# A change to a kernel

A Trainium2 kernel in Tile. Each change is traced through the code before it is run; then its result is given, and at the end why.

## The inputs

The reference program's inputs, by name, type and shape:

~~~text
x: float32 [64, 32, 256]
ctx_1024: float32 [64, 257, 256]
L0_xattn_Wq: float32 [256, 256]
L0_xattn_bq: float32 [256]
L0_xattn_Wk: float32 [256, 256]
L0_xattn_bk: float32 [256]
L0_xattn_Wv: float32 [256, 256]
L0_xattn_bv: float32 [256]
L0_xattn_Wo: float32 [256, 256]
L0_xattn_bo: float32 [256]
L0_attn_Wqkv: float32 [256, 768]
L0_attn_bqkv: float32 [768]
L0_attn_Wout: float32 [256, 256]
L0_attn_bout: float32 [256]
L0_attn_Wgate: float32 [256, 256]
L0_attn_bgate: float32 [256]
L0_attn_pos_bias: float32 [40, 16]
L0_ffn_w_gate: float32 [768, 256]
L0_ffn_w_up: float32 [768, 256]
L0_ffn_w_down: float32 [256, 768]
L1_xattn_Wq: float32 [256, 256]
L1_xattn_bq: float32 [256]
L1_xattn_Wk: float32 [256, 256]
L1_xattn_bk: float32 [256]
L1_xattn_Wv: float32 [256, 256]
L1_xattn_bv: float32 [256]
L1_xattn_Wo: float32 [256, 256]
L1_xattn_bo: float32 [256]
L1_attn_Wqkv: float32 [256, 768]
L1_attn_bqkv: float32 [768]
L1_attn_W1p: float32 [256, 64]
L1_attn_W2p: float32 [256, 64]
L1_attn_plucker_scale: float32 [16]
L1_attn_Wout: float32 [256, 256]
L1_attn_bout: float32 [256]
L1_ffn_w1_w: float32 [1024, 256]
L1_ffn_w1_s: float32 [1024]
L1_ffn_w2_w: float32 [1024, 256]
L1_ffn_w2_s: float32 [1024]
L1_ffn_h1_w: float32 [1024, 1024]
L1_ffn_h1_s: float32 [1024]
L1_ffn_h2_w: float32 [1024, 1024]
L1_ffn_h2_s: float32 [1024]
L1_ffn_w3_w: float32 [256, 1024]
L1_ffn_w3_s: float32 [256]
~~~

## The kernel

This version passes the check below. Parts that the changes do not touch are left out, as marked.

~~~python
from contextlib import ExitStack
import numpy as np
import concourse.bass as bass
import concourse.tile as tile
from concourse import bass_isa, mybir
from concourse._compat import with_exitstack
from concourse.masks import make_identity
F32 = mybir.dt.float32
F32R = mybir.dt.float32r
I32 = mybir.dt.int32
I16 = mybir.dt.int16
AF = mybir.ActivationFunctionType
ALU = mybir.AluOpType
AX = mybir.AxisListType
PSUM = bass.MemoryType.PSUM
B, L, D, S = 64, 32, 256, 257
H, HD = 16, 16
NT = B * L
P = 128
NTILE = NT // P
NST = NTILE // 4
ST = 4 * P
# ... lines 23 to 29 left out
_COLS = {}
# ... lines 31 to 45 left out
def bc(ap, axis, n):
    a = ap.unsqueeze(axis)
    shape = list(a.shape)
    shape[axis] = n
    return a.to_broadcast(shape)
@with_exitstack
def tile_perceiver(ctx: ExitStack, tc: tile.TileContext, d: dict, out: bass.AP):
    nc = tc.nc
    const = ctx.enter_context(tc.tile_pool(name="const", bufs=1))
    small = ctx.enter_context(tc.tile_pool(name="small", bufs=3))
    ps = {}
    def psum_plan(stack, **bufs):
        ps.clear()
        for tag, n in bufs.items():
            ps[tag] = stack.enter_context(
                tc.tile_pool(name=f"ps_{tag}", bufs=n, space=PSUM, reuse_waits="tile")
            )
    def bank(tag):
        tag = tag if tag in ps else "mm"
        return ps[tag].tile([P, 512], F32, tag=tag, name=tag)
# ... lines 66 to 89 left out
    ident = const.tile([P, P], F32, tag="ident", name="ident")
# ... lines 91 to 113 left out
    mask0 = bc(causal, 1, 32)
    h4 = const.tile([P, 4], F32, tag="h4", name="h4")
    nc.vector.tensor_tensor(h4, h8[:, 0:4], h8[:, 4:8], ALU.add)
    bias_of_head = {}
    for _b in ("x0_bk", "a0_bk", "a1_bk"):
        bh = const.tile([P, 2, 4], F32, tag=f"bh_{_b}", name=f"bh_{_b}")
        c0 = _COLS[_b][0]
        nc.vector.tensor_tensor(bh, bc(cols[:, c0 : c0 + 2], 2, 4), bc(h4, 1, 2), ALU.mult)
        bias_of_head[_b] = bh
# ... lines 123 to 129 left out
    def ln_stats(t0, n, tag):
        st6 = small.tile([P, n, 6], F32, tag=f"st6{tag}", name="st6", bufs=1)
        mv = small.tile([P, n, 2], F32, tag=f"mv{tag}", name="mv", bufs=2)
        for i in range(n):
            nc.vector.bn_stats(st6[:, i, :], x[:, t0 + i, :])
            nc.vector.bn_aggr(mv[:, i, :], st6[:, i, :])
        rstd = small.tile([P, n], F32, tag=f"rstd{tag}", name="rstd", bufs=2)
        nc.gpsimd.tensor_tensor(rstd, mv[:, :, 1], eps.to_broadcast([P, n]), ALU.add)
        nc.gpsimd.tensor_tensor(rstd, rstd, mhalf.to_broadcast([P, n]), ALU.pow)
        return mv, rstd
    def ln_transposed(pool, t0, stats, i0, dst):
        mv, rstd = stats
        xns = []
        for i in range(4):
            xn = pool.tile([P, D], F32, tag="xn", name="xn", bufs=3)
            nc.vector.tensor_scalar(
                xn, x[:, t0 + i, :], mv[:, i0 + i, 0:1], rstd[:, i0 + i : i0 + i + 1],
                ALU.subtract, ALU.mult,
            )
            xns.append(xn)
        for k in range(2):
            pt = bank("tr" if "tr" in ps else "mm")
            for i in range(4):
                nc.tensor.transpose(
                    pt[:, i * P : (i + 1) * P], xns[i][:, k * P : (k + 1) * P], ident
                )
            nc.scalar.copy(dst[:, k, :], pt)
    def proj_T(w, c0, src, i):
        pm = mm_bank(i)
        for k in range(2):
            nc.tensor.matmul(
                pm, lhsT=w[:, k, c0 : c0 + P], rhs=src[:, k, :], start=(k == 0), stop=(k == 1)
            )
        return pm
    def proj_qk(pool, w, c0, src, bias, tag):
        o = pool.tile([P, 2, ST], F32, tag=tag, name=tag, bufs=2)
        for m in range(2):
            pm = proj_T(w, c0 + m * P, src, m)
            nc.scalar.activation(o[:, m, :], pm, AF.Identity, bias=col(bias, m))
        return o
    def row2(pool, name):
        r2 = pool.tile([P, 2, D], F32, tag=f"r_{name}", name="row2", bufs=1)
        nc.gpsimd.tensor_copy(r2, bc(row(name), 1, 2))
        return r2
    def proj_v(w, c0, src, r2, vz):
        pm = bank("mm")
        for i in range(2):
            for k in range(2):
                nc.tensor.matmul(
                    pm[:, i * D : (i + 1) * D],
                    lhsT=src[:, k, i * P : (i + 1) * P],
                    rhs=w[:, k, c0 : c0 + D],
                    start=(k == 0), stop=(k == 1),
                )
        nc.vector.tensor_tensor(
            vz.rearrange("p i q c e -> p (i q) c e")[:, :, 0:3:2, :],
            pm.rearrange("p (q c e) -> p q c e", c=2, e=HD),
            r2.rearrange("p i (q c e) -> p (i q) c e", c=2, e=HD),
# ... lines 188 to 194 stand in the diff
                lT, jb = extra
                for b in range(4):
                    at = i * P + b * L
                    for r in range(2):
                        rs = slice(64 * r, 64 * r + 64)
                        nc.tensor.matmul(
                            sc[b * L : (b + 1) * L, r, c0 : c0 + 256],
                            lhsT=lT[rs, at : at + L],
                            rhs=jb[rs, 4 * i + b].rearrange("p h s -> p (h s)"),
                            start=True, stop=False,
                        )
            for m in range(2):
                for b in range(4):
                    at = i * P + b * L
                    for r in range(2):
                        rs = slice(64 * r, 64 * r + 64)
                        nc.tensor.matmul(
                            sc[b * L : (b + 1) * L, r, c0 + m * P : c0 + (m + 1) * P],
                            lhsT=qT[rs, m, at : at + L],
                            rhs=kb[rs, m, 4 * i + b].rearrange("p h s -> p (h s)"),
                            start=extra is None, stop=extra is None or m == 1,
                        )
        return sc
    def pair_exp(pool, sc, mask):
        sm = pool.tile([P, 32, L], F32, tag="sm", name="sm", bufs=2)
        nc.vector.tensor_tensor(
            sm, sc.rearrange("p r (x s) -> p (r x) s", s=L), mask, ALU.add
        )
        mx = small.tile([P, 32], F32, tag="mx", name="mx")
        nc.vector.tensor_reduce(mx, sm, AX.X, ALU.max)
        nc.vector.tensor_tensor(sm, sm, bc(mx, 2, L), ALU.subtract)
# ... lines 226 to 249 stand in the diff
                    for j in range(4):
                        h8 = 2 * j + h2
                        nc.tensor.matmul(
                            po[32 * j : 32 * j + 32, i2 * 256 + m * P : i2 * 256 + (m + 1) * P],
                            lhsT=vz[:, i2, 4 * m + j, h2 : h2 + 2, :].rearrange("p c e -> p (c e)"),
                            rhs=pb[:, (h8 // 4) * 16 + i2 * 8 + m * 4 + h8 % 4].rearrange(
                                "p b l -> p (b l)"
                            ),
                            start=(h2 == 0), stop=(h2 == 1),
                        )
        oT = pool.tile([P, 2, 2, P], F32, tag="oT2", name="oT2", bufs=2)
        if gate is None:
            nc.scalar.copy(oT, po.rearrange("p (i m n) -> p i m n", i=2, m=2))
        else:
            nc.vector.tensor_tensor(
                oT, po.rearrange("p (i m n) -> p i m n", i=2, m=2),
# ... lines 266 to 273 stand in the diff
                    py[:, i2 * D : (i2 + 1) * D], lhsT=oT[:, i2, m, :], rhs=w[:, m, :],
                    start=(m == 0), stop=(m == 1),
                )
        xs = x[:, 2 * n : 2 * n + 2, :]
        nc.vector.tensor_tensor(xs, py.rearrange("p (i e) -> p i e", i=2), xs, ALU.add)
    def absmax(dst, src):
        nc.vector.tensor_reduce(dst, src, AX.X, ALU.max, apply_absolute_value=True)
    def normalized(pool, n, stats):
        mv, rstd = stats
        xns = []
        for i in range(2):
            xn = pool.tile([P, D], F32, tag="xn", name="xn", bufs=4)
            nc.vector.tensor_scalar(
                xn, x[:, 2 * n + i, :], mv[:, i, 0:1], rstd[:, i : i + 1],
                ALU.subtract, ALU.mult,
            )
            xns.append(xn)
        return xns
    def transposed(xns, dst, mx=None):
        pt = bank("mm")
        for k in range(2):
            for i in range(2):
                nc.tensor.transpose(
                    pt[:, k * 2 * P + i * P : k * 2 * P + (i + 1) * P],
                    xns[i][:, k * P : (k + 1) * P], ident,
                )
        nc.scalar.copy(dst, pt.rearrange("p (k n) -> p k n", k=2))
        if mx is not None:
            absmax(mx, pt)
    def norm_T(pool, n, dst, mx=None):
        transposed(normalized(pool, n, ln_stats(2 * n, 2, "pr")), dst, mx)
    def proj2(w, c0, src):
        pm = bank("mm")
        for m in range(2):
            for k in range(2):
                nc.tensor.matmul(
                    pm[:, m * 2 * P : (m + 1) * 2 * P],
                    lhsT=w[:, k, c0 + m * P : c0 + (m + 1) * P], rhs=src[:, k, :],
                    start=(k == 0), stop=(k == 1),
                )
        return pm.rearrange("p (m n) -> p m n", m=2)
    def queries2(pool, w, c0, src, bias):
        return queries_from(pool, proj2(w, c0, src), bias)
    def queries_from(pool, pm, bias):
        q = pool.tile([P, 2, 2 * P], F32, tag="qT", name="qT", bufs=2)
        for m in range(2):
            nc.scalar.activation(q[:, m, :], pm[:, m], AF.Identity, bias=col(bias, m))
        return q
    def keys2(pool, w, c0, src, bias):
        pm = proj2(w, c0, src)
        kb = pool.tile([P, 2, 8, 4, L], F32, tag="kb", name="kb", bufs=2)
        bh = bias_of_head[bias]
        for m in range(2):
            for h in range(4):
                nc.scalar.activation(
                    kb[:, m, :, h, :], pm[:, m].rearrange("p (b l) -> p b l", l=L),
                    AF.Identity, bias=bh[:, m, h : h + 1], scale=h4[:, h : h + 1],
                )
        return kb
    def add_row2(n, name):
        xs = x[:, 2 * n : 2 * n + 2, :]
        nc.gpsimd.tensor_tensor(xs, xs, bc(row(name), 1, 2), ALU.add)
    def attend2(pool, n, qT, kb, vz, mask, w, gate=None):
        pe = pair_exp(pool, pair_scores(qT, kb), mask)
        yield
        pb = pair_spread(pool, pair_weights(pool, pe))
        yield
        oT = pair_sums(pool, pb, vz, gate)
        yield
        pair_out(n, oT, w)
    j_lines = const.tile([P, P], F32, tag="j_lines", name="j_lines")
    own_head = const.tile([P, 8], F32, tag="own_head", name="own_head")
    def lines_matrices(pool):
        last = pool.tile([96, 6], F32, tag="last6", name="last6")
# ... lines 348 to 366 left out
        pm = bank("mm")
# ... lines 368 to 375 left out
        pm = bank("mm")
        nc.tensor.matmul(pm[:, :P], lhsT=to, rhs=half, start=True, stop=True)
        nc.vector.tensor_copy(j_lines, pm[:, :P])
    def inverse_root(pool, y, v):
        shape = list(v.shape)
        bits = pool.tile(shape, I32, tag="ir_b", name="ir_b")
        nc.vector.tensor_scalar(bits, v.bitcast(I32), 1, None, ALU.arith_shift_right)
        nc.vector.tensor_scalar(
            y.bitcast(I32), bits, -1.0, float(0x5F3759DF), ALU.mult, ALU.add
        )
        t = pool.tile(shape, F32, tag="ir_t", name="ir_t")
        h = pool.tile(shape, F32, tag="ir_h", name="ir_h")
        nc.vector.tensor_scalar(h, v, -0.5, None, ALU.mult)
        for _ in range(3):
            nc.vector.tensor_tensor(t, y, y, ALU.mult)
            nc.vector.tensor_tensor(t, t, h, ALU.mult)
            nc.vector.scalar_tensor_tensor(y, t, 1.5, y, ALU.add, ALU.mult)
    def value_tiles(pool, n):
        vzs = []
        for i in range(n):
            vz = pool.tile([P, 2, 8, 3, HD], F32, tag=f"vz{i}", name=f"vz{i}", bufs=1)
            nc.gpsimd.memset(vz, 0.0)
            vzs.append(vz)
        i = 0
        while True:
            yield vzs[i % n]
            i += 1
# ... lines 403 to 410 left out
    def dequantize(pool):
        for name, dst, no, ni in (
            ("f0_gt", wgtT, F0, D), ("f0_up", wupT, F0, D), ("f0_dn", wdnT, D, F0),
        ):
# ... lines 415 to 432 left out
            for n0 in range(0, len(blocks), 4):
                yield
                pt = bank("mm")
# ... lines 436 to 440 left out
    with (
        ExitStack() as psx,
        tc.tile_pool(name="w_l0", bufs=1) as wp,
        tc.tile_pool(name="l0", bufs=1) as pool,
    ):
        psum_plan(psx, mm=3, o=1, sc2=2)
        NP2 = NTILE // 2
# ... lines 448 to 469 left out
        vzs = value_tiles(pool, 4)
# ... lines 471 to 473 left out
        def pair_x0(n):
            xT = pool.tile([P, 2, 2 * P], F32, tag="xT", name="xT", bufs=2)
            norm_T(pool, n, xT)
            add_row2(n, "x0_bo")
            vz = next(vzs)
            cs = cTs[n]
            proj_v(x0_wv, 0, cs, r2_x0, vz)
            qT = queries2(pool, x0_wq, 0, xT, "x0_bq")
            kb = keys2(pool, x0_wk, 0, cs, "x0_bk")
# ... lines 483 to 485 left out
        def pair_a0(n):
            xT = pool.tile([P, 2, 2 * P], F32, tag="xT", name="xT", bufs=2)
            norm_T(pool, n, xT)
            add_row2(n, "a0_bo")
            vz = next(vzs)
            proj_v(a0_wqkv, 2 * D, xT, r2_a0, vz)
            qT = queries2(pool, a0_wqkv, 0, xT, "a0_bq")
            gate = pool.tile([P, 2, 2 * P], F32, tag="gate", name="gate", bufs=4)
# ... lines 494 to 499 left out
            kb = keys2(pool, a0_wqkv, D, xT, "a0_bk")
# ... lines 501 to 523 left out
        for _ in dequantizing:
            pass
    w_l1 = upto_f1.enter_context(tc.tile_pool(name="w_l1", bufs=1, reuse_waits="tile"))
# ... lines 527 to 530 left out
    a1_wqkv = load_w(w_l1, "a1_wqkv", 3 * D)
    a1_wp = load_w(w_l1, "a1_wp", P)
    a1_wo = load_w(w_l1, "a1_wo", D)
# ... lines 534 to 539 left out
    wck_pool = checkp.enter_context(tc.tile_pool(name="wck", bufs=1, side="right", reuse_waits="tile"))
# ... lines 541 to 558 left out
    psum_plan(ps4, pp=3, o=2)
    magic = const.tile([P, 1], F32, tag="magic", name="magic")
    nc.gpsimd.memset(magic, MAGIC)
    def wide():
        return ps["pp"].tile([P, 2, ST], F32, tag="pp", name="pp")
    def low(t):
        return t.bitcast(I16).rearrange("p (n two) -> p n two", two=2)[:, :, 0]
    with tc.tile_pool(name="f0", bufs=1, reuse_waits="tile") as pool:
# ... lines 567 to 580 left out
        xT = f0_xT
# ... lines 582 to 604 left out
        for c in range(NC):
            project(wgtT, g, c, mx)
            next(checking, None)
            next(checking, None)
        for _ in checking:
# ... lines 610 to 614 left out
        for c in range(NC):
            project(wupT, u, c, mxu)
            gm = chunk(g, c)
            nc.scalar.activation(gm, gm, AF.Identity, bias=magic, scale=rg)
            sig = pool.tile([P, 1024], F32, tag="sig", name="sig", bufs=3)
            nc.scalar.activation(sig, low(gm), AF.Sigmoid, scale=sg)
            nc.vector.tensor_scalar(sig, sig, 192.0, 192.0 + 65535.0 / 65536.0, ALU.add, ALU.min)
            nc.vector.scalar_tensor_tensor(gm, sig, 192.0, low(gm), ALU.subtract, ALU.mult)
# ... lines 623 to 626 left out
        for c in range(NC):
            gm, um = chunk(g, c), chunk(u, c)
            nc.scalar.activation(um, um, AF.Identity, bias=magic, scale=ru)
            nc.scalar.activation(gm, gm, AF.Identity, bias=magic, scale=rh)
# ... lines 631 to 635 left out
        for n in range(NST):
            for m3 in range(2):
                um = u[:, 3 * m3 : 3 * m3 + 3, n * ST : (n + 1) * ST]
                if n == 0:
                    nc.vector.tensor_scalar(um, um, ro, MAGIC, ALU.mult, ALU.add)
                else:
                    nc.scalar.activation(um, um, AF.Identity, bias=magic, scale=ro)
                nc.vector.tensor_scalar(um, um, MAGIC, None, ALU.subtract)
            for t in range(4 * n, 4 * n + 4, 2):
                po = bank("o")
                for i in range(2):
                    for m in range(NF):
                        nc.tensor.matmul(
                            po[:, i * D : (i + 1) * D],
                            lhsT=u[:, m, (t + i) * P : (t + i + 1) * P], rhs=wdnT[:, m, :],
                            start=(m == 0), stop=(m == NF - 1),
                        )
                xs = x[:, t : t + 2, :].rearrange("p t e -> p (t e)")
                nc.vector.scalar_tensor_tensor(xs, po, so, xs, ALU.mult, ALU.add)
    upto_x1.close()
    ps4.close()
    ps4 = ExitStack()
# ... lines 658 to 663 stand in the diff
    ):
        bv2 = pool.tile([P, 2, D], F32, tag="bv2", name="bv2")
        nc.gpsimd.tensor_copy(bv2, bc(row("x1_bv"), 1, 2))
        h2m = pool.tile([P, 2], F32, tag="h2m", name="h2m")
        nc.vector.tensor_reduce(h2m, h8.rearrange("p (r h) -> p h r", h=2), AX.X, ALU.add)
        h2one = pool.tile([P, 2], F32, tag="h2one", name="h2one")
        nc.vector.tensor_scalar(h2one, h2m, 4.0, None, ALU.mult)
        cts = {}
        def load_ctx(b2):
            if b2 < B // 2:
                cts[b2] = pool.tile([P, 2, 2, S], F32, tag="ct", name="ct", bufs=3)
                for k in range(2):
                    nc.sync.dma_start(cts[b2][:, k], ctx_v[:, k, 2 * b2 : 2 * b2 + 2, :])
        last_v = dram.tile([B, D], F32, tag="last_v", name="last_v")
        def last_values():
            pm = bank("mm")
            for k in range(2):
                nc.tensor.matmul(
                    pm[:B, :D], lhsT=last_c[:, k, :], rhs=x1_wv[:, k, :],
                    start=(k == 0), stop=(k == 1),
                )
            v = pool.tile([B, D], F32, tag="v_last", name="v_last")
            nc.vector.tensor_tensor(v, pm[:B, :D], row("x1_bv")[:B], ALU.add)
            nc.sync.dma_start(last_v, v)
        bs = [{} for _ in range(B)]
        ts = [{} for _ in range(NTILE)]
        qTs = {}
        def spread2(t):
            i = t % 2
            qb = pool.tile([P, 2, 4, 2, L], F32, tag="qb", name="qb", bufs=2)
            for m in range(2):
                nc.vector.tensor_tensor(
                    qb[:, m],
                    bc(qTs[t // 2][:, m, i * P : (i + 1) * P].rearrange("p (b l) -> p b l", b=4), 2, 2),
                    bc(bc(h2m, 1, 4), 3, L),
# ... lines 699 to 701 left out
        def stats_of(n):
            qTs[n] = ln_stats(2 * n, 2, "pr")
        def normalize(n):
            qTs[n] = normalized(pool, n, qTs[n])
            add_row2(n, "x1_bo")
        def inputs(n):
            xT = pool.tile([P, 2, 2 * P], F32, tag="xT", name="xT", bufs=1)
            transposed(qTs[n], xT)
            qTs[n] = xT
        def queries(n):
            qTs[n] = queries2(pool, x1_wq, 0, qTs[n], "x1_bq")
        def keys_m(b, m):
            w = bs[b]
            if m == 0:
                w["kb"] = pool.tile([P, 2, S], F32, tag="kb", name="kb", bufs=2)
# ... lines 717 to 736 left out
        def scores(b):
            w = bs[b]
            qb, kb = ts[b // 4]["qb"], w["kb"]
            sc = ps["s4"].tile([P, 4, 512], F32, tag="s4", name="s4")
            for m in range(2):
                for r in range(4):
                    rs = slice(32 * r, 32 * r + 32)
                    nc.tensor.matmul(
                        sc[64 * m : 64 * m + 64, r, :S],
                        lhsT=qb[rs, m, b % 4].rearrange("p h l -> p (h l)"),
                        rhs=kb[rs, m, :],
                        start=True, stop=True,
                    )
            nm = small.tile([P, 4], F32, tag="nm", name="nm", bufs=3)
            nc.vector.tensor_reduce(nm, sc[:, :, :S], AX.X, ALU.max, negate=True)
            w.update(sc=sc, nm=nm)
            w["pe"] = pool.tile([P, 4, S], F32, tag="pe", name="pe", bufs=2)
            w["sums"] = small.tile([P, 4], F32, tag="sums4", name="sums", bufs=3)
# ... lines 755 to 778 left out
        def turn(b):
            pe = bs[b]["pe"]
            pT = pool.tile([P, 2, 4, P], F32, tag="pT", name="pT", bufs=1)
            for c in range(2):
                pt = bank("mm")
# ... lines 784 to 793 left out
        def weigh(b):
# ... lines 795 to 797 left out
            po, vb, pT = ts[t]["po"], bs[b]["vb"], bs[b]["pT"]
# ... lines 799 to 807 left out
        def last_row(t):
            vx = pool.tile([P, D], F32, tag="vx", name="vx", bufs=2)
            for j in range(4):
                nc.sync.dma_start(
                    vx[j * L : (j + 1) * L, :], last_v[4 * t + j, :].partition_broadcast(L)
                )
            ts[t]["vx"] = vx
        def close_sums(t):
            w = ts[t]
            w["tmp"] = pool.tile([P, H, HD], F32, tag="tmpx", name="tmpx", bufs=1)
            nc.gpsimd.tensor_tensor(
                w["tmp"], w["vx"].rearrange("p (h e) -> p h e", e=HD), bc(w["px"], 2, HD), ALU.mult
            )
            pv = w["po"].rearrange("p (b m h l) -> p m h b l", b=4, m=2, h=2)
            w["o1"] = pool.tile([P, 2, 4, L], F32, tag="o1", name="o1", bufs=1)
            for m in range(2):
                nc.scalar.activation(w["o1"][:, m], pv[:, m, 0], AF.Copy, scale=h2one[:, 0:1])
            for m in range(2):
                nc.vector.scalar_tensor_tensor(
                    w["o1"][:, m], pv[:, m, 1], h2one[:, 1:2], w["o1"][:, m], ALU.mult, ALU.add
                )
        def close_turn(t):
            w = ts[t]
            pt = bank("mm")
            for k in range(2):
                nc.tensor.transpose(
                    pt[:, k * P : (k + 1) * P],
                    w["tmp"].rearrange("p h e -> p (h e)")[:, k * P : (k + 1) * P],
                    ident,
                )
            w["oT"] = pool.tile([P, 2, P], F32, tag="oT", name="oT", bufs=1)
            nc.vector.tensor_tensor(
                w["oT"], pt[:, : 2 * P].rearrange("p (k n) -> p k n", k=2),
                w["o1"].rearrange("p m b l -> p m (b l)"), ALU.add,
            )
        def close_out(t):
            py = bank("mm")
            for k in range(2):
                nc.tensor.matmul(
                    py[:, :D], lhsT=ts[t]["oT"][:, k, :], rhs=x1_wo[:, k, :],
                    start=(k == 0), stop=(k == 1),
                )
            nc.vector.tensor_tensor(x[:, t, :], py[:, :D], x[:, t, :], ALU.add)
# ... lines 851 to 856 left out
            return f1_first[name][:, k, :], w
        for b2 in range(3):
            load_ctx(b2)
        stats_of(0)
        normalize(0)
        inputs(0)
        queries(0)
        spread2(0)
        keys_m(0, 0)
# ... lines 866 to 880 stand in the diff
                if f + 1 < B:
                    keys_m(f + 1, 0)
                    keys_m(f + 1, 1)
                    if f % 2 == 1:
                        load_ctx((f + 5) // 2)
                if f < B:
                    exps(f, 1, 4)
                    if f % 4 == 1:
                        last_row(f // 4)
                if 0 <= f - 1 < B:
                    weights(f - 1)
                if f + 1 < B:
# ... lines 893 to 901 stand in the diff
                        stats_of(n1)
                    elif f % 8 == 3:
                        normalize(n1)
                    elif f % 8 == 4:
                        inputs(n1)
                    elif f % 8 == 5:
                        queries(n1)
                if f % 4 == 2 and f // 4 + 1 < NTILE:
                    spread2(f // 4 + 1)
                if f % 12 == 7 and f < 48:
# ... lines 912 to 1055 stand in the diff
    nc.gpsimd.partition_all_reduce(lost2, lost1, P, bass_isa.ReduceOp.max)
    flag = small.tile([P, 1], I32, tag="flag", name="flag", bufs=1)
    nc.vector.tensor_scalar(flag, lost2, 0.0, None, ALU.is_gt)
    upto_f1.close()
    general = nc.values_load(flag[0:1, 0:1], min_val=0, max_val=1)
    def add_out(pool, t, po):
        y = pool.tile([P, D], F32, tag="y", name="y", bufs=2)
        nc.vector.tensor_tensor(y, po[:, :D], w3_s, ALU.mult)
        nc.vector.tensor_tensor(y, y, x[:, t, :], ALU.add)
        nc.sync.dma_start(out_v[:, t, :], y)
    def feed_forward_exact(ctx):
        psum_plan(ctx, tr=2, mm=4, o=2)
        wp = ctx.enter_context(tc.tile_pool(name="w_f1", bufs=1))
        pool = ctx.enter_context(tc.tile_pool(name="f1", bufs=1))
# ... lines 1070 to 1078 left out
        def mm2(pm, w, k0, c0, hl, n, kt):
            for k in range(kt):
                for part in range(2):
                    nc.tensor.matmul(
                        pm, lhsT=w[:, k, c0 : c0 + P], rhs=hl[k][:, part, :],
                        start=(k == 0 and part == 0), stop=(k == kt - 1 and part == 1),
                    )
        def split(src, dst):
            nc.vector.tensor_copy(dst[:, 0, :], src)
            nc.vector.tensor_tensor(dst[:, 1, :], src, dst[:, 0, :].bitcast(F32), ALU.subtract)
        def parts():
            return pool.tile([P, 2, ST], F32R, tag="hl", name="hl", bufs=15)
        def input_of(st):
            mv, rstd = ln_stats(4 * st, 4, "st")
            xns = []
            for i in range(4):
                xn = pool.tile([P, D], F32, tag="xn", name="xn", bufs=4)
                nc.vector.tensor_scalar(
                    xn, x[:, 4 * st + i, :], mv[:, i, 0:1], rstd[:, i : i + 1],
                    ALU.subtract, ALU.mult,
                )
                xns.append(xn)
            xT = []
            for k in range(2):
                pt = bank("tr")
                for i in range(4):
                    nc.tensor.transpose(
                        pt[:, i * P : (i + 1) * P], xns[i][:, k * P : (k + 1) * P], ident
                    )
                hl = pool.tile([P, 2, ST], F32R, tag="xT", name="xT", bufs=2)
# ... lines 1109 to 1111 left out
        xT = [first_x[:, k] for k in range(2)]
        for st in range(NST):
            if st > 0:
                xT = input_of(st)
            h = []
            for m in range(MF):
                pa = bank("mm")
                mm2(pa, w["f1_w1"], 0, m * P, xT, ST, 2)
                pb = bank("mm")
                mm2(pb, w["f1_w2"], 0, m * P, xT, ST, 2)
                sl = pool.tile([P, ST], F32, tag="sl", name="sl", bufs=2)
# ... lines 1123 to 1126 left out
                hl = parts()
                split(sl, hl)
                h.append(hl)
            for name, sc in (("f1_h1", "h1_s"), ("f1_h2", "h2_s")):
                hn = []
                for m in range(MF):
                    pm = bank("mm")
                    mm2(pm, w[name], 0, m * P, h, ST, MF)
                    g = pool.tile([P, ST], F32, tag="sl", name="g", bufs=2)
                    nc.scalar.activation(g, pm, AF.Gelu, scale=col(sc, m))
                    hl = parts()
# ... lines 1138 to 1140 left out
            for i in range(4):
                po = bank("o")
# ... lines 1143 to 1150 left out
    def feed_forward(ctx):
        psum_plan(ctx, tr=2, mm=2, sc=2, o=2)
        wp = ctx.enter_context(tc.tile_pool(name="w_f1", bufs=1))
        pool = ctx.enter_context(tc.tile_pool(name="f1", bufs=1))
        w = {name: load_w(wp, name, n, kt=kt) for name, kt, n in F1_W}
        for st in range(NST):
            xT = pool.tile([P, 2, ST], F32, tag="xT", name="xT", bufs=1)
            ln_transposed(pool, 4 * st, ln_stats(4 * st, 4, "st"), 0, xT)
            h = pool.tile([P, MF, ST], F32, tag="h", name="h", bufs=2)
            for m in range(MF):
                pa = proj_T(w["f1_w1"], m * P, xT, 0)
                sl = pool.tile([P, ST], F32, tag="sl", name="sl", bufs=2)
                nc.scalar.activation(sl, pa, AF.Silu, scale=col("w1_s", m))
                pb = proj_T(w["f1_w2"], m * P, xT, 1)
# ... lines 1165 to 1178 left out
            for i in range(4):
                po = bank("o")
# ... lines 1181 to 1203 left out
def _layout(a):
    T = np.ascontiguousarray
    x0, a0, f0 = (lambda n: a["L0_xattn_" + n]), (lambda n: a["L0_attn_" + n]), (lambda n: a["L0_ffn_" + n])
    x1, a1, f1 = (lambda n: a["L1_xattn_" + n]), (lambda n: a["L1_attn_" + n]), (lambda n: a["L1_ffn_" + n])
    ctx = a["ctx_1024"]
# ... lines 1209 to 1258 left out
~~~

## The check

Each version is built for the chip and then run in the instruction-level simulator with its race detector on. The run must end, and the outputs must be finite and agree with the reference within bounds. A version can fail by a data race, a semaphore race, a deadlock, NaN or inf, wrong values, a read of memory that it has not written, or a refusal by the build. The simulator fills memory that was never written with NaN and refuses most reads of bytes that still belong to an earlier tile. Tile gives a tile its slot at its first write; tiles of one tag take their slots in the order in which the code first writes them, while other ready work may be reordered; a deadlock over slots is found when the kernel is built.

## Change 1, to the kernel above

~~~diff
--- before.py
+++ after.py
@@ -188,7 +188,10 @@
             ALU.add,
         )
     def pair_scores(qT, kb, extra=None):
-        sc = ps["sc2"].tile([P, 2, 512], F32, tag="sc2", name="sc2")
+        if "sc2" in ps:
+            sc = ps["sc2"].tile([P, 2, 512], F32, tag="sc2", name="sc2")
+        else:
+            sc = ps["s4"].tile([P, 4, 512], F32, tag="s4", name="s4")[:, 0:2]
         for i in range(2):
             c0 = i * 256
             if extra is not None:
@@ -226,24 +229,28 @@
         nc.scalar.activation(sm, sm, AF.Exp)
         return sm
     def pair_weights(pool, pe):
+        return pair_turn(pool, pair_scaled(pe))
+    def pair_scaled(pe):
         sums = small.tile([P, 32], F32, tag="sums", name="sums")
         nc.vector.tensor_reduce(sums, pe, AX.X, ALU.add)
         rec = small.tile([P, 32], F32, tag="rec2", name="rec2")
         nc.vector.reciprocal(rec, sums)
         nc.vector.tensor_tensor(pe, pe, bc(rec, 2, L), ALU.mult)
+        return pe
+    def pair_turn(pool, pe):
         pt = pool.tile([P, 32, L], F32, tag="pt", name="pt", bufs=1)
         nc.vector.transpose(
             pt.rearrange("p x l -> p (x l)"), pe.rearrange("p x l -> p (x l)")
         )
         return pt
-    def pair_spread(pool, pt, b0=0, b1=4, pb=None):
+    def pair_spread(pool, pt, b0=0, b1=4, pb=None, bufs=2):
         if pb is None:
-            pb = pool.tile([P, 32, 4, L], F32, tag="pb", name="pb", bufs=2)
+            pb = pool.tile([P, 32, 4, L], F32, tag="pb", name="pb", bufs=bufs)
         for b in range(b0, b1):
             nc.scalar.activation(pb[:, :, b, :], pt, AF.Copy, scale=bmask[:, b : b + 1])
         return pb
-    def pair_sums(pool, pb, vz, gate=None):
-        po = bank("o")
+    def pair_sums(pool, pb, vz, gate=None, tag="o"):
+        po = bank(tag)
         for i2 in range(2):
             for m in range(2):
                 for h2 in range(2):
@@ -266,8 +273,8 @@
                 gate.rearrange("p m (i n) -> p i m n", i=2), ALU.mult,
             )
         return oT
-    def pair_out(n, oT, w):
-        py = bank("o")
+    def pair_out(n, oT, w, tag="o"):
+        py = bank(tag)
         for i2 in range(2):
             for m in range(2):
                 nc.tensor.matmul(
@@ -658,6 +665,12 @@
     psum_plan(ps4, s4=1, mm=3, o=1)
     w_f1a = ctx.enter_context(tc.tile_pool(name="w_f1a", bufs=1, side="right", reuse_waits="tile"))
     f1_first = {}
+    def parts_of(hl, src):
+        nc.scalar.copy(hl[:, 0, :], src)
+        nc.vector.tensor_tensor(hl[:, 1, :], src, hl[:, 0, :].bitcast(F32), ALU.subtract)
+    first_x = ctx.enter_context(
+        tc.tile_pool(name="f1_x", bufs=1, side="right", reuse_waits="tile")
+    ).tile([P, 2, 2, ST], F32R, tag="f1_x0", name="f1_x0")
     with (
         tc.tile_pool(name="x1", bufs=1, reuse_waits="tile") as pool,
         tc.tile_pool(name="x1_dram", bufs=1, space=bass.MemoryType.DRAM) as dram,
@@ -866,15 +879,177 @@
         keys_m(0, 1)
         values(0)
         last_values()
+        vzs = value_tiles(pool, 2)
+        NP = 2 * H
+        NP2 = NTILE // 2
+        lns = []
+        for i in range(2):
+            ln = pool.tile([P, 2, H, 8], F32, tag=f"ln{i}", name=f"ln{i}")
+            nc.gpsimd.memset(ln, 0.0)
+            lns.append(ln)
+        r2 = row2(pool, "a1_bv")
+        jobs = [{} for _ in range(NP2)]
+        def a1_stats(n):
+            jobs[n]["stats"] = ln_stats(2 * n, 2, "pr")
+        def a1_input(n):
+            w = jobs[n]
+            xns = normalized(pool, n, w["stats"])
+            add_row2(n, "a1_bo")
+            w["xT"] = pool.tile([P, 2, 2 * P], F32, tag="xT2", name="xT2", bufs=1)
+            transposed(xns, w["xT"])
+        def points(n):
+            w = jobs[n]
+            p1 = pool.tile([P, 2, 2, 2, 16], F32, tag="p1", name="p1")
+            p2 = pool.tile([P, 2, 2, 2, 16], F32, tag="p2", name="p2")
+            pm = bank("mm")
+            for i in range(2):
+                for k in range(2):
+                    nc.tensor.matmul(
+                        pm[:, i * P : (i + 1) * P], lhsT=w["xT"][:, k, i * P : (i + 1) * P],
+                        rhs=a1_wp[:, k, :], start=(k == 0), stop=(k == 1),
+                    )
+            pv = pm[:, : 2 * P].rearrange("p (i q m r c) -> p q i r m c", i=2, q=2, m=2, r=2)
+            for q, pq in ((0, p1), (1, p2)):
+                for i in range(2):
+                    nc.scalar.copy(pq[:, i], pv[:, q, i])
+            w["points"] = p1, p2
+        def lines(n):
+            w = jobs[n]
+            p1, p2 = w["points"]
+            a = p1.rearrange("p i r m (h c) -> p (i r m h) c", c=4)
+            b = p2.rearrange("p i r m (h c) -> p (i r m h) c", c=4)
+            w["ln"] = lns[n % 2]
+            lv = w["ln"].rearrange("p i h c -> p (i h) c")[:, :, 0:6]
+            tmp = pool.tile([P, NP, 6], F32, tag="lt", name="lt")
+            c0 = 0
+            for f in range(3):
+                m = 3 - f
+                fa = a[:, :, f : f + 1].to_broadcast([P, NP, m])
+                fb = b[:, :, f : f + 1].to_broadcast([P, NP, m])
+                sl = slice(c0, c0 + m)
+                nc.vector.tensor_tensor(lv[:, :, sl], b[:, :, f + 1 : 4], fa, ALU.mult)
+                nc.vector.tensor_tensor(tmp[:, :, sl], a[:, :, f + 1 : 4], fb, ALU.mult)
+                c0 += m
+            nc.vector.tensor_tensor(lv, lv, tmp, ALU.subtract)
+            nc.vector.tensor_tensor(tmp, lv, lv, ALU.mult)
+            w["ss"] = pool.tile([P, NP], F32, tag="ss", name="ss", bufs=1)
+            nc.vector.tensor_reduce(w["ss"], tmp, AX.X, ALU.add)
+        def unit_lines(n):
+            w = jobs[n]
+            ss = w["ss"]
+            nc.vector.tensor_scalar(ss, ss, 1e-24, None, ALU.max)
+            rn = pool.tile([P, NP], F32, tag="rn", name="rn", bufs=1)
+            inverse_root(pool, rn, ss)
+            lv = w["ln"].rearrange("p i h c -> p (i h) c")[:, :, 0:6]
+            nc.vector.tensor_tensor(lv, lv, bc(rn, 2, 6), ALU.mult)
+        def lines_T(n):
+            w = jobs[n]
+            pt = bank("mm")
+            for i in range(2):
+                nc.tensor.transpose(
+                    pt[:, i * P : (i + 1) * P], w["ln"][:, i].rearrange("p h c -> p (h c)"), ident
+                )
+            w["lT"] = pool.tile([P, 2 * P], F32, tag="lT", name="lT", bufs=1)
+            nc.scalar.copy(w["lT"], pt[:, : 2 * P])
+        def lines_J(n):
+            w = jobs[n]
+            pj = bank("mm")
+            nc.tensor.matmul(pj[:, : 2 * P], lhsT=j_lines, rhs=w["lT"], start=True, stop=True)
+            w["jT"] = pool.tile([P, 2 * P], F32, tag="jT", name="jT", bufs=1)
+            nc.scalar.copy(w["jT"], pj[:, : 2 * P])
+        def spread_J(n, h0, h1):
+            w = jobs[n]
+            if h0 == 0:
+                w["jb"] = pool.tile([P, 8, 8, L], F32, tag="jb", name="jb", bufs=1)
+            for h in range(h0, h1):
+                nc.scalar.activation(
+                    w["jb"][:, :, h, :], w["jT"].rearrange("p (b l) -> p b l", b=8), AF.Copy,
+                    scale=own_head[:, h : h + 1],
+                )
+        def a1_keys(n, m):
+            w = jobs[n]
+            if m == 0:
+                w["kb"] = pool.tile([P, 2, 8, 4, L], F32, tag="kb2", name="kb2", bufs=1)
+            pm = bank("mm")
+            for k in range(2):
+                nc.tensor.matmul(
+                    pm[:, : 2 * P], lhsT=a1_wqkv[:, k, D + m * P : D + (m + 1) * P],
+                    rhs=w["xT"][:, k, :], start=(k == 0), stop=(k == 1),
+                )
+            for h in range(4):
+                nc.scalar.activation(
+                    w["kb"][:, m, :, h, :], pm[:, : 2 * P].rearrange("p (b l) -> p b l", l=L),
+                    AF.Identity, bias=bias_of_head["a1_bk"][:, m, h : h + 1], scale=h4[:, h : h + 1],
+                )
+        def a1_queries(n):
+            w = jobs[n]
+            w["qT"] = queries_from(pool, proj2(a1_wqkv, 0, w["xT"]), "a1_bq")
+        def a1_values(n):
+            w = jobs[n]
+            w["vz"] = next(vzs)
+            proj_v(a1_wqkv, 2 * D, w["xT"], r2, w["vz"])
+        def a1_scores(n):
+            w = jobs[n]
+            w["pe"] = pair_exp(pool, pair_scores(w["qT"], w["kb"], (w["lT"], w["jb"])), mask0)
+        def a1_spread(n, b0, b1):
+            w = jobs[n]
+            w["pb"] = pair_spread(pool, w["pt"], b0, b1, w.get("pb"), bufs=1)
+        def first_xT(n):
+            xT = pool.tile([P, 2, 2 * P], F32, tag="xT2", name="xT2", bufs=1)
+            norm_T(pool, n, xT)
+            for k in range(2):
+                parts_of(first_x[:, k, :, n * 2 * P : (n + 1) * 2 * P], xT[:, k, :])
+        def a1_step(n, k):
+            w = jobs[n]
+            if k == 0:
+                a1_stats(n)
+            elif k == 1:
+                a1_input(n)
+            elif k == 2:
+                points(n)
+            elif k == 3:
+                a1_keys(n, 0)
+                lines(n)
+            elif k == 4:
+                a1_keys(n, 1)
+                unit_lines(n)
+            elif k == 5:
+                lines_T(n)
+                a1_queries(n)
+                lines_J(n)
+            elif k == 6:
+                spread_J(n, 0, 4)
+            elif k == 7:
+                spread_J(n, 4, 8)
+                a1_values(n)
+            elif k == 8:
+                a1_scores(n)
+            elif k == 9:
+                pair_scaled(w["pe"])
+            elif k == 10:
+                w["pt"] = pair_turn(pool, w["pe"])
+                a1_spread(n, 0, 2)
+            elif k == 11:
+                a1_spread(n, 2, 4)
+            elif k == 12:
+                w["oT"] = pair_sums(pool, w["pb"], w["vz"], tag="mm")
+            elif k == 14:
+                pair_out(n, w["oT"], a1_wo, tag="mm")
         raw = None
         with tc.manual_schedule(engines={nc.tensor.engine, nc.vector.engine, nc.scalar.engine, nc.gpsimd.engine}):
-            for f in range(B + 4):
+            for f in range(B + 19):
                 n1 = f // 8 + 1
-                if f < B:
+                late = [(f - 12) // 8 - 1, (f - 12) % 8 + 8]
+                early = [(f - 12) // 8, (f - 12) % 8]
+                steps = [(n, k) for n, k in (late, early) if 0 <= n < NP2]
+                swap = f % 8 == 5 and 0 <= (f - 13) // 8 - 1
+                if f < B and not swap:
                     scores(f)
                 if 0 <= f - 2 < B:
                     weigh(f - 2)
-                if f >= 5 and f % 4 == 1:
+                if f < B and swap:
+                    scores(f)
+                if f >= 5 and f % 4 == 1 and (f - 5) // 4 < NTILE:
                     close_sums((f - 5) // 4)
                 if f < B:
                     exps(f, 0, 1)
@@ -893,9 +1068,11 @@
                     values(f + 1)
                 if 0 <= f - 1 < B:
                     turn(f - 1)
-                if f >= 6 and f % 4 == 2:
+                for n, k in steps:
+                    a1_step(n, k)
+                if f >= 6 and f % 4 == 2 and (f - 6) // 4 < NTILE:
                     close_turn((f - 6) // 4)
-                if f >= 7 and f % 4 == 3:
+                if f >= 7 and f % 4 == 3 and (f - 7) // 4 < NTILE:
                     close_out((f - 7) // 4)
                 if n1 < NTILE // 2:
                     if f % 8 == 0:
@@ -912,144 +1089,9 @@
                     raw = first_weights(f // 12)
                 if f % 12 == 9 and f < 48:
                     nc.scalar.copy(*raw)
+                if f in (46, 54):
+                    first_xT((f - 46) // 8)
     ps4.close()
-    def parts_of(hl, src):
-        nc.scalar.copy(hl[:, 0, :], src)
-        nc.vector.tensor_tensor(hl[:, 1, :], src, hl[:, 0, :].bitcast(F32), ALU.subtract)
-    first_x = ctx.enter_context(
-        tc.tile_pool(name="f1_x", bufs=1, side="right", reuse_waits="tile")
-    ).tile([P, 2, 2, ST], F32R, tag="f1_x0", name="f1_x0")
-    with ExitStack() as psx, tc.tile_pool(name="a1", bufs=1, reuse_waits="tile") as pool:
-        psum_plan(psx, mm=3, o=1, sc2=2)
-        vzs = value_tiles(pool, 4)
-        NP = 2 * H
-        def two_line_tiles():
-            lns = []
-            for i in range(2):
-                ln = pool.tile([P, 2, H, 8], F32, tag=f"ln{i}", name=f"ln{i}")
-                nc.gpsimd.memset(ln, 0.0)
-                lns.append(ln)
-            while True:
-                yield lns[0]
-                yield lns[1]
-        line_tiles = two_line_tiles()
-        def points(xT):
-            p1 = pool.tile([P, 2, 2, 2, 16], F32, tag="p1", name="p1")
-            p2 = pool.tile([P, 2, 2, 2, 16], F32, tag="p2", name="p2")
-            pm = bank("mm")
-            for i in range(2):
-                for k in range(2):
-                    nc.tensor.matmul(
-                        pm[:, i * P : (i + 1) * P], lhsT=xT[:, k, i * P : (i + 1) * P],
-                        rhs=a1_wp[:, k, :], start=(k == 0), stop=(k == 1),
-                    )
-            pv = pm[:, : 2 * P].rearrange("p (i q m r c) -> p q i r m c", i=2, q=2, m=2, r=2)
-            for q, pq in ((0, p1), (1, p2)):
-                for i in range(2):
-                    nc.scalar.copy(pq[:, i], pv[:, q, i])
-            return p1, p2
-        def lines_of(p1, p2):
-            a = p1.rearrange("p i r m (h c) -> p (i r m h) c", c=4)
-            b = p2.rearrange("p i r m (h c) -> p (i r m h) c", c=4)
-            ln = next(line_tiles)
-            lv = ln.rearrange("p i h c -> p (i h) c")[:, :, 0:6]
-            tmp = pool.tile([P, NP, 6], F32, tag="lt", name="lt")
-            c0 = 0
-            for f in range(3):
-                n = 3 - f
-                fa = a[:, :, f : f + 1].to_broadcast([P, NP, n])
-                fb = b[:, :, f : f + 1].to_broadcast([P, NP, n])
-                sl = slice(c0, c0 + n)
-                nc.vector.tensor_tensor(lv[:, :, sl], b[:, :, f + 1 : 4], fa, ALU.mult)
-                nc.vector.tensor_tensor(tmp[:, :, sl], a[:, :, f + 1 : 4], fb, ALU.mult)
-                c0 += n
-            nc.vector.tensor_tensor(lv, lv, tmp, ALU.subtract)
-            nc.vector.tensor_tensor(tmp, lv, lv, ALU.mult)
-            ss = pool.tile([P, NP], F32, tag="ss", name="ss", bufs=1)
-            nc.vector.tensor_reduce(ss, tmp, AX.X, ALU.add)
-            nc.vector.tensor_scalar(ss, ss, 1e-24, None, ALU.max)
-            rn = pool.tile([P, NP], F32, tag="rn", name="rn", bufs=1)
-            inverse_root(pool, rn, ss)
-            nc.vector.tensor_tensor(lv, lv, bc(rn, 2, 6), ALU.mult)
-            return ln
-        def lines_T(ln):
-            pt = bank("mm")
-            for i in range(2):
-                nc.tensor.transpose(
-                    pt[:, i * P : (i + 1) * P], ln[:, i].rearrange("p h c -> p (h c)"), ident
-                )
-            lT = pool.tile([P, 2 * P], F32, tag="lT", name="lT", bufs=2)
-            nc.scalar.copy(lT, pt[:, : 2 * P])
-            return lT
-        def lines_J(lT):
-            pj = bank("mm")
-            nc.tensor.matmul(pj[:, : 2 * P], lhsT=j_lines, rhs=lT, start=True, stop=True)
-            jT = pool.tile([P, 2 * P], F32, tag="jT", name="jT", bufs=2)
-            nc.scalar.copy(jT, pj[:, : 2 * P])
-            jb = pool.tile([P, 8, 8, L], F32, tag="jb", name="jb", bufs=2)
-            nc.gpsimd.tensor_tensor(
-                jb, bc(jT.rearrange("p (b l) -> p b l", b=8), 2, 8), bc(bc(own_head, 1, 8), 3, L),
-                ALU.mult,
-            )
-            return jb
-        r2 = row2(pool, "a1_bv")
-        NP2 = NTILE // 2
-        jobs = [{} for _ in range(NP2)]
-        def stats(n):
-            if n < NP2:
-                jobs[n]["stats"] = ln_stats(2 * n, 2, "pr")
-        def first_xT(n):
-            xT = pool.tile([P, 2, 2 * P], F32, tag="xT", name="xT", bufs=2)
-            norm_T(pool, n, xT)
-            for k in range(2):
-                parts_of(first_x[:, k, :, n * 2 * P : (n + 1) * 2 * P], xT[:, k, :])
-        with tc.manual_schedule(engines={nc.tensor.engine, nc.vector.engine, nc.scalar.engine, nc.gpsimd.engine}):
-            stats(0)
-            for s in range(-2, NP2 + 2):
-                new = jobs[s + 2] if s + 2 < NP2 else None
-                nxt = jobs[s + 1] if 0 <= s + 1 < NP2 else None
-                now = jobs[s] if 0 <= s < NP2 else None
-                last = jobs[s - 1] if 0 <= s - 1 < NP2 else None
-                old = jobs[s - 2] if 0 <= s - 2 < NP2 else None
-                if new is not None:
-                    xns = normalized(pool, s + 2, new["stats"])
-                    add_row2(s + 2, "a1_bo")
-                if now is not None:
-                    sc = pair_scores(now["qT"], now["kb"], (now["lT"], now["jb"]))
-                if nxt is not None:
-                    nxt["lT"] = lines_T(nxt["ln"])
-                if new is not None:
-                    new["xT"] = pool.tile([P, 2, 2 * P], F32, tag="xT", name="xT", bufs=2)
-                    transposed(xns, new["xT"])
-                if last is not None:
-                    pt = pair_weights(pool, last["pe"])
-                if nxt is not None:
-                    nxt["kb"] = keys2(pool, a1_wqkv, D, nxt["xT"], "a1_bk")
-                if old is not None:
-                    oT = pair_sums(pool, old["pb"], old["vz"])
-                if now is not None:
-                    now["pe"] = pair_exp(pool, sc, mask0)
-                if new is not None:
-                    pp = points(new["xT"])
-                if nxt is not None:
-                    nxt["jb"] = lines_J(nxt["lT"])
-                    pq = proj2(a1_wqkv, 0, nxt["xT"])
-                if last is not None:
-                    last["pb"] = pair_spread(pool, pt, 0, 2)
-                if nxt is not None:
-                    nxt["qT"] = queries_from(pool, pq, "a1_bq")
-                if last is not None:
-                    pair_spread(pool, pt, 2, 4, last["pb"])
-                stats(s + 3)
-                if new is not None:
-                    new["ln"] = lines_of(*pp)
-                if old is not None:
-                    pair_out(s - 2, oT, a1_wo)
-                if new is not None:
-                    new["vz"] = next(vzs)
-                    proj_v(a1_wqkv, 2 * D, new["xT"], r2, new["vz"])
-                if s >= NP2:
-                    first_xT(s - NP2)
     MF = F1 // P
     out_v = out.rearrange("(t p) e -> p t e", p=P)
     lost2 = small.tile([P, 1], F32, tag="lost2", name="lost2", bufs=1)
~~~

### Trace

1. Hunks in order.
- `pair_scores`: takes `sc2`, or else the first two banks of the four-bank tile `s4`.
- `pair_weights` splits into `pair_scaled` and `pair_turn`. `pair_spread` gets `bufs`. `pair_sums` and `pair_out` get `tag`.
- `parts_of` and the `first_x` tile (pool `f1_x`, right side) move ahead of the x1 pool.
- The a1 code moves into pool `x1`. Tags include `vz0/1`, `ln0/1`, `p1`, `p2`, `lt`, `ss`, `rn`, `xT2`, `lT`, `jT`, `jb`, `kb2`, `sm`, `pt`, `pb`, `oT2`, and the shared `qT` and `xn`. `jb` is now built by ACT instead of GpSimd.
- The loop becomes `range(B + 19)`. `swap` moves one `scores`. Bounds are added to `close_*`. `a1_step` runs after `turn`.
- `first_xT` runs at f = 46 and 54. The old a1 block and its PSUM plan go.

2. Step indices. NTILE = 16, NP2 = 8, B = 64. `early` gives step k = 0..7 of job n at f = 8n+12+k, and `late` gives k = 8..15 of the same job at the same formula. Job 0 starts at f = 12. Job 3 runs k = 0 at f = 36. Job 7 reaches k = 14 at f = 56+12+14 = 82, the last f of `range(83)`. All eight jobs finish.

3. Does `a1_stats(n)` see finished x tiles? `close_out(t)` runs at f = 4t+7, so tile 2n+1 closes at 8n+11, and `a1_stats(n)` is at 8n+12. For n = 0 that is 11 before 12; for n = 7 it is 67 before 68, with `(67-7)//4 = 15 < NTILE`. `close_out(15)` still runs because `f >= 7 and f % 4 == 3 and (f - 7) // 4 < NTILE` admits it. Closed.

4. PSUM. `psum_plan(ps4, s4=1, mm=3, o=1)` is 4+3+1 = 8 banks. `a1_scores` at f % 8 == 4 takes `s4` after `scores(f)` and after both `exps(f, ...)` calls in the same trip, so the readers of the earlier `s4` tile come before it in program order. `pair_exp` follows at once with the add that reads `sc`. The next `scores` comes one trip later. The view `[:, 0:2]` is [P, 2, 512], the shape used before, and each matmul writes 256 or 128 columns inside one bank. In the `extra` path, `start=True` for a region comes from the `jb` product, and the `qT` products accumulate with `start=False`. For fixed b and r, c0 = 0 runs to its end before c0 = 256 starts. The second start clears bits over bank × quadrant, as the Trainium skill's PSUM page says, but by then the c0 = 0 group is complete. Closed.

5. Shared tag `qT`, bufs=2. x1 `queries` writes at f % 8 == 5 (say f = 5), last read by `spread2` at f = 10. `a1_queries` writes at f % 8 == 1 (f = 17 for job 0), read at f = 20. The x1 write at f = 13 follows the read at 10 of the tile from 5. The write at 17 wants a slot of two, held by the tile of 5 (done) and the tile of 13 (busy until 18). The write at 21 comes after 18. Closed.

6. Shared tag `xn`, bufs=4. x1 `normalize` at f % 8 == 3 is consumed by `inputs` at 4; a1 `normalized` is made and transposed at 5. `first_xT` makes and consumes its pair at 6. No four-tile excess. Closed.

7. Single-buffer a1 tags over one job period of 8 trips: `lT` k = 5..8, `jT` k = 5..7, `jb` k = 6..8, `kb2` k = 3..8, `pb` k = 10..12, `pt` k = 10..11, `ss` k = 3..4. Each span is shorter than 8, so job n+1 writes after the last reader of job n. `vz` has two tiles, k = 7..12. These close.

8. Tag `xT2`, bufs=1: its writers are `a1_input(n)` at k = 1 and `first_xT`. The job's readers are `points` (k = 2), `a1_keys(n, 0)` (k = 3), `a1_keys(n, 1)` (k = 4), `a1_queries` (k = 5) and `a1_values` (k = 7). Between jobs, k = 1 of job n+1 is k = 9 of job n, after k = 7. Between jobs it closes.

9. Does `first_xT` fall in the free window? The window is after k = 7 (f % 8 == 3) and before the next k = 1 (f % 8 == 5). The code has `if f in (46, 54): first_xT((f - 46) // 8)`, and 46 % 8 == 6. At f = 45, (45-12)//8 = 4 and (45-12)%8 = 1, so `a1_input(4)` writes job 4's `xT2`. At f = 46, k = 2: `points(4)`. Then, later in the same trip, `xT = pool.tile([P, 2, 2 * P], F32, tag="xT2", name="xT2", bufs=1)` is made by `first_xT(0)`, and `norm_T` reaches `nc.scalar.copy(dst, pt.rearrange(...))`, its first write. Job 4's tile is still to be read by `a1_keys(4, 0)` at 47, `a1_keys(4, 1)` at 48, `a1_queries(4)` at 49 and `a1_values(4)` at 51.

10. Can the slot come free while that copy waits? The block is under `tc.manual_schedule(engines={nc.tensor.engine, nc.vector.engine, nc.scalar.engine, nc.gpsimd.engine})`, so ACT keeps the written order and everything of ACT after the copy waits behind it. TensorE would have to run through f = 51 alone. The `pt` bank of `transposed` stays held, since its reader is the blocked copy: one of three `mm` banks. `a1_keys(4, 0)` takes a second, and its readers are `nc.scalar.activation` calls behind the copy. `a1_keys(4, 1)` takes the third, also read only by ACT. `lines_T(4)` at f = 49 needs another `mm` bank, and none can be released. `a1_queries(4)` and `a1_values(4)` stand after it in TensorE's order, so job 4's `xT2` never gets its last reads.

11. The cycle is therefore: ACT copy into the new `xT2` → release of the old `xT2` → TensorE matmuls of `a1_queries`/`a1_values` → an `mm` bank → ACT activations behind the copy. Other users of `mm` in trips 47 and 48 (`turn`, `keys_m`) can only make it tighter. It does not depend on timing.

12. Would the read instead see wrong bytes? The new tile gets the slot only at its first write, and the old tile's release depends on all its accessors, those of f = 47..51 included. So the wait stands and no overwrite occurs. f = 54 repeats the fault with job 5: k = 2, readers at 55..59.

13. Remaining places. `first_xT(0)` reads x after `pair_out(0)` at f = 26, and `first_xT(1)` at 54 after 34: values in order. `first_x` is allocated before use. `add_row2(n, "a1_bo")` on GpSimd follows `normalized` in program order, and Tile tracks the write after read. `spread_J` on ACT reads `own_head` [P, 1] columns, a legal scale operand in SBUF. The space total of pool `x1` cannot be formed because its companions are partly left out.

14. Weighing: the slot cycle at f = 46 on tag `xT2` is certain on every schedule and is met when slots are assigned in the build. A refusal for space is possible but not shown. The forecast is a deadlock over the single `xT2` slot.

Verdict before the run: it deadlocks (chance of passing: 4 in 100).

### Result

The version deadlocked.

~~~text
DeadlockException: Deadlock detected!
Tile vx_8964 (needed by I-8965, InstDMACopy from kernel.py::824) is waiting for a slot of tag 'vx' (without tag= or offset=, a tile's tag is its name) of pool 'x1' (bufs=2); all of that tag's slots are held by vx_8054, vx_8530.
Tile ct_8524 (needed by I-8525, InstDMACopy from kernel.py::689) is waiting for a slot of tag 'ct' (without tag= or offset=, a tile's tag is its name) of pool 'x1' (bufs=3); all of that tag's slots are held by ct_7802, ct_8048, ct_8276.
Tile xT2_8213 (needed by I-8232, InstTensorCopy from kernel.py::307) is waiting for a slot of tag 'xT2' (without tag= or offset=, a tile's tag is its name) of pool 'x1' (bufs=1); all of that tag's slots are held by xT2_8100.
Tile mm_8293 (needed by I-8294, InstMatmult from kernel.py::744) is waiting for a slot of tag 'mm' (without tag= or offset=, a tile's tag is its name) of pool 'ps_mm' (bufs=3); all of that tag's slots are held by mm_8227, mm_8268, mm_8272.
If the tiles on a line above must be live at the same time, raise bufs= for their tag or give some of them another tag.
  line 1297, in kernel: with tile.TileContext(nc) as tc:
~~~

## Trying a fix

Steps 9 to 12 found it. `xT2_8213`, needed by the `InstTensorCopy` of `transposed`, waits for `xT2_8100` of job 4; `mm_8293` finds its three banks held, as step 11's cycle needs. `vx` and `ct` queue behind. The same slip at f = 54 is mended too.

~~~diff
--- before.py
+++ after.py
@@ -1090,6 +1090,6 @@
                 if f % 12 == 9 and f < 48:
                     nc.scalar.copy(*raw)
-                if f in (46, 54):
-                    first_xT((f - 46) // 8)
+                if f in (44, 52):
+                    first_xT((f - 44) // 8)
     ps4.close()
     MF = F1 // P
~~~

At f = 44 and 52 the last `xT2` read, `a1_values` at 43 and 51, is past, and `a1_input` writes at 45 and 53. `pair_out` of jobs 0 and 1 ended at 26 and 34. The two slots of `mvpr` carry the a1 statistics and those of `first_xT`; the `xn` pair fits its four. No space is added. A fault in left-out lines, or one this deadlock hid, remains the risk, and it is modest. Chance of passing: 85 in 100.

The patched version passed the check.

The run confirms that calls at f = 44 and 52 end the deadlock and that no second fault stood behind it; the patched version was not run on a chip. The patch cures the fault and gives up no part of the change: both calls stay in the loop, each two trips earlier. That `vx` and `ct` "queue behind" is a likely reading, not something the message or the run shows. No other printed place needs mending.

## Why change 1 failed

The deciding rule, a tile takes its slot at its first write, comes from the statement of the check. With `bufs=1` for `xT2`, that first write has to wait for every reader of the tile before it. Before the change `first_xT` ran only at `if s >= NP2`, when the jobs' last reads of tag `xT` were already behind it in the written order, and that tag had `bufs=2`.

On a chip. The build stops while the instructions are being ordered, so no program exists and nothing reaches a chip.

The trace in hindsight. Step 9 decided it: `first_xT(0)` at f = 46 falls between job 4's `xT2` write at 45 and its last read at 51. The window that it names, after f % 8 == 3 and before f % 8 == 5, is where the patched version puts the calls.

Step 10 is false in the bank count. "`a1_keys(4, 0)` takes a second": at f = 47 `keys_m(48, 0)` and `keys_m(48, 1)` stand before `a1_step`, and likely take the second and third banks, so "`a1_keys(4, 1)` takes the third" is false too. "`lines_T(4)` at f = 49 needs another `mm` bank": the message has a matmul at line 744 waiting, in x1 lines left out of the print, not in `lines_T`. TensorE stops earlier, likely in `values(48)`. Step 11's remark that such users make it tighter was right. Steps 10 and 11 also rest on what `manual_schedule` enforces, which is not printed.

The patched version settles the space doubt of steps 13 and 14: it keeps the same tiles and passes.

To carry over. When a helper that allocates from a `bufs=1` tag is inserted into a hand-ordered pipeline, list the trips from first write to last read of every other user of the tag and check that the helper's own span, from first write to last read and by its place in the loop body, falls in a gap. Outside a gap the helper's first write must wait, and the wait becomes a deadlock when a read still owed to the earlier tile needs, directly or through another slot, work that stands behind that write.
